# A change to a kernel

A Trainium2 kernel in raw Bass. Each change is traced through the code before it is run; then its result is given, and at the end why.

## The inputs

From the reference program:

~~~python
kernel_name = 'mk_adj_ffn_d1_adj_r2_02df37'
~~~

The reference program's inputs, by name, type and shape:

~~~text
x: float32 [128, 128, 256]
adj: float32 [128, 128, 128]
L0_gnn_Wv: float32 [256, 256]
L0_gnn_bv: float32 [256]
L0_gnn_aw: float32 [512, 1]
L0_gnn_ab: float32 [1]
L0_gnn_Wk: float32 [3, 256, 256]
L0_gnn_bk: float32 [3, 256]
L0_ffn_switch_w: float32 [16, 256]
L0_ffn_switch_b: float32 [16]
L0_ffn_expert_w: float32 [16, 256, 256]
L0_ffn_expert_b: float32 [16, 256]
~~~

## The kernel

This version passes the check below. Parts that the changes do not touch are left out, as marked.

~~~python
from contextlib import ExitStack
import concourse.bass as bass
from concourse import mybir
P = 128
ALU = mybir.AluOpType
ACT = mybir.ActivationFunctionType
F32 = mybir.dt.float32
F32R = mybir.dt.float32r
BF16 = mybir.dt.bfloat16
U32 = mybir.dt.uint32
I32 = mybir.dt.int32
AX_X = mybir.AxisListType.X
EPS = 1e-5
ROW_EPS = 1e-12
SLOPE = 0.2
CAPACITY_FACTOR = 1.2
BODY = 16
G = 4
FILL_AT = 1
NOWHERE = 1.0e6
LAG_X1 = 2
LAG_XFT = 3
LAG_ROUTE = 7
LAG_OUT = 10
LEAD_STATS = 7
LEAD_X0 = 2
LEAD_XT = 1
FIRST_STEP = 4
LAG_TILE = 16
REST = 2
def graph_then_experts(nc, x, adj, WvT, bv, aw, ab, Wk, bk, swT, sb_, ewT, eb, out):
    B, N, D = x.shape
    KT = D // P
    E = swT.shape[1]
    TOK = B * N
    CAP = int(CAPACITY_FACTOR * TOK / E)
    TILES = P * E
    TOP = E * CAP + E - 1
    ROWS = E * (P + CAP)
    TILE_U = E * P
    ROW = D + 4
    NMR, RSTD, PROB, TOKEN = D, D + 1, D + 2, D + 3
    NV = 4
    W0C = D + NV
    PASSES = B // BODY
    RB, RI, RY = 4, 8, 8
    EPP = 2
    NB = BODY // G
    NG = B // G
    WOVEN = B + 1 - FIRST_STEP * G - LAG_TILE
    STEPPED = (NG - FIRST_STEP) * G
    LASTS = 2 * E - 1
    NT = STEPPED + LASTS
    assert N == P and Wk.shape[0] == 3 and B % BODY == 0 and G == 4
    rowbuf = nc.dram_tensor("rowbuf", [ROWS, ROW], F32, kind="Internal").ap()
    parts = nc.dram_tensor("parts", [2, E, D], F32R, kind="Internal").ap()
    with ExitStack() as ctx:
        def sb(name, shape, dt=F32):
            return ctx.enter_context(nc.sbuf_tensor(name, shape, dt))
        def psum(name):
            return ctx.enter_context(nc.psum_tensor(name, [P, 512], F32))
        def sem(name):
            return ctx.enter_context(nc.semaphore(name))
        ps_z0 = [psum("ps_z0a"), psum("ps_z0b")]
# ... lines 65 to 73 left out
        onesf = sb("onesf", [P, P])
        steps_bf = sb("steps_bf", [P, P], BF16)
        before_bf = sb("before_bf", [P, P], BF16)
        two_ones = sb("two_ones", [P, P], F32R)
        rev = sb("rev", [P, G, E])
        swb = sb("swb", [P, E])
        sw = sb("sw", [P, KT, E])
# ... lines 81 to 96 left out
        lent_b = sb("lent_b", [P, 3 * D])
        bkr = lent_b[:].rearrange("p (k d) -> p k d", k=3)
        bias = sb("bias", [P, D])
        hb = sb("hb", [P, 2, D])
        ebr = sb("ebr", [E, D])
        ebh = sb("ebh", [E, D], F32R)
        ebl = sb("ebl", [E, D], F32R)
        ebp = sb("ebp", [P, E * D], F32R)
        ewr = sb("ewr", [P, EPP, KT, D])
        ewh = sb("ewh", [P, E, KT, D], F32R)
        ewl = sb("ewl", [P, E, KT, D], F32R)
        xin = sb("xin", [P, BODY, D])
        ain = sb("ain", [P, BODY, N])
        rows = sb("rows", [P, BODY, ROW])
        rin = sb("rin", [P, RI, ROW])
# ... lines 112 to 119 left out
        xth = sb("xth", [P, RB, D], F32R)
        xtl = sb("xtl", [P, RB, D], F32R)
# ... lines 122 to 132 left out
        st2 = sb("st2", [P, 2, 6])
        mv2 = sb("mv2", [P, 2 * G, 2])
# ... lines 135 to 157 left out
        tab_exp = sb("tab_exp", [P, NT], U32)
# ... lines 159 to 180 left out
        d_w = sem("d_w")
        s_hb = sem("s_hb")
        d_eb = sem("d_eb")
        d_ebp = sem("d_ebp")
        s_eb = sem("s_eb")
        s_ebz = sem("s_ebz")
        d_ew = [sem(f"d_ew{q}") for q in range(EPP)]
        d_x = [sem(f"d_x{q}") for q in range(NB)]
        d_a = [sem(f"d_a{q}") for q in range(NB)]
        d_fill = sem("d_fill")
        d_scat = [sem(f"d_scat{q}") for q in range(NB)]
# ... lines 192 to 194 left out
        s_pc = sem("s_pc")
# ... lines 196 to 221 left out
        s_x1 = sem("s_x1")
        s_st2 = sem("s_st2")
        s_mv2 = sem("s_mv2")
# ... lines 225 to 241 left out
        s_odw = sem("s_odw")
# ... lines 243 to 246 left out
        s_tab = sem("s_tab")
# ... lines 248 to 252 left out
        b_y = sem("b_y")
# ... lines 254 to 257 left out
        def phase_a(eng, slot_fn, first, last):
            def run(it, lo, hi):
                for k in range(lo, hi):
                    slot_fn(it, k)
            run(0, first, BODY)
            for it in range(1, PASSES - 1):
                run(it, 0, BODY)
            run(PASSES - 1, 0, BODY + last)
        def valid(it, rel):
            return not isinstance(it, int) or 0 <= it * BODY + rel < B
        def ge(eng, s, value):
            if not isinstance(value, int) or value > 0:
                eng.wait_ge(s, value)
        def alone(eng):
            eng.sem_inc(s_passed, 1)
        def bat(it, rel):
            return it * NB + rel // G
        def xr(i):
            return 2 + i % 2 if i < WOVEN else i % RB
        def before_in(i):
            return max((j for j in range(max(0, i - RB), i) if xr(j) == xr(i)), default=-1)
        def step_of(i):
            return min(i // G, STEPPED // G) + 1
        def woven(it, k):
            i = it * BODY + k - FIRST_STEP * G - LAG_TILE
            return i if 0 <= i < WOVEN else None
        def tailed(it, k):
            i = it * BODY + k - (B + 1 + REST) + WOVEN
            return i if i >= WOVEN else None
        fill = rin[:, RI - 1, :]
        ewh_f = ewh[:].rearrange("p e t f -> p (e t f)")
        ewl_f = ewl[:].rearrange("p e t f -> p (e t f)")
        ewr_f = ewr[:].rearrange("p e t f -> p (e t f)")
        EW = KT * D
        def piece_at(it, k):
            m = it * BODY + k - 1
            return m if 0 <= m < E * KT else None
        def piece(w, m):
            return w[:, m * D:(m + 1) * D]
        def staged(m):
            return ewr_f[:, m % (EPP * KT) * D:(m % (EPP * KT) + 1) * D]
        @block.sync
        def _(sp):
# ... lines 301 to 303 left out
            def load(c, q):
                sp.dma_start(xin[:, q * G:(q + 1) * G, :], xd[c]).then_inc(d_x[q], 16)
                sp.dma_start(ain[:, q * G:(q + 1) * G, :], ad[c]).then_inc(d_a[q], 16)
            def load_expert(e):
                if e >= EPP:
                    sp.wait_ge(s_ewl, (e - EPP + 1) * KT)
                sp.dma_start(ewr[:, e % EPP], ewT[e].rearrange("(t p) f -> p t f", p=P)).then_inc(d_ew[e % EPP], 16)
            sp.dma_start(xin[:, 0:G, :], xd[0]).then_inc(d_x[0], 16)
            sp.dma_start(wvt, WvT.rearrange("(t p) d -> p t d", p=P)).then_inc(d_v, 16)
            sp.dma_start(awt[:], aw.rearrange("p (h t) -> p h t", h=2)).then_inc(d_v, 16)
            sp.dma_start(bvt[:], bv).then_inc(d_v, 16)
            sp.dma_start(abt[:], ab.rearrange("(a o) -> a o", a=1).to_broadcast([P, 1])).then_inc(d_v, 16)
            sp.dma_start(bkr, bk.rearrange("(a k) d -> a k d", a=1).to_broadcast([P, 3, D])).then_inc(d_w, 16)
            for kt in range(KT):
                ks = slice(kt * P, (kt + 1) * P)
                sp.dma_start(w12r[:, kt, 0:D], Wk[2, ks, :]).then_inc(d_w, 16)
                sp.dma_start(w12r[:, kt, D:2 * D], Wk[1, ks, :]).then_inc(d_w, 16)
                sp.dma_start(w0r[:, kt, 0:D], Wk[0, ks, :]).then_inc(d_w, 16)
            sp.dma_start(xin[:, G:2 * G, :], xd[1]).then_inc(d_x[1], 16)
            sp.dma_start(ain[:, 0:G, :], ad[0]).then_inc(d_a[0], 16)
            sp.dma_start(swb[:], sb_.rearrange("(a o) -> a o", a=1).to_broadcast([P, E])).then_inc(d_w, 16)
            sp.dma_start(sw[:], swT.rearrange("(t p) e -> p t e", p=P)).then_inc(d_w, 16)
            sp.dma_start(ain[:, G:2 * G, :], ad[1]).then_inc(d_a[1], 16)
            sp.dma_start(ebr[:], eb).then_inc(d_eb, 16)
            load(2, 2)
            load_expert(0)
            for q in range(3, NB):
                load(q, q)
            load_expert(1)
            sp.wait_ge(s_eb, 2)
            sp.dma_start(parts[0].bitcast(F32), ebh[:].bitcast(F32)).then_inc(d_ebp, 16)
            sp.dma_start(parts[1].bitcast(F32), ebl[:].bitcast(F32)).then_inc(d_ebp, 16)
            sp.wait_ge(d_ebp, 32)
            sp.wait_ge(s_ebz, 1)
            sp.dma_start(ebp[0:2, :].bitcast(F32), parts.rearrange("r e d -> r (e d)").bitcast(F32)).then_inc(d_ebp, 16)
            def store(c):
                sp.wait_ge(s_odw, (c + 1) * G)
                par = c % 2
                sp.dma_start(outd[c], od[:, par * G:(par + 1) * G, :]).then_inc(d_out[par], 16)
            def load_tile(i):
                if i >= RI:
                    sp.wait_ge(b_fin, i - RI + 1)
                first = sp.value_load(tab_row[0:1, i:i + 1], min_val=0, max_val=TOP)
                sp.dma_start(rin[:, i % RI, :], rowbuf[bass.ds(first, P, E), :]).then_inc(d_row[i % RI], 16)
            def load_step(c):
                sp.wait_ge(d_scat[c % NB], 16 * G * (c // NB + 1))
                if c == FIRST_STEP:
                    sp.wait_ge(d_fill, 16)
                if c >= FIRST_STEP:
                    sp.wait_ge(s_tab, c - FIRST_STEP + 1)
                    for i in range((c - FIRST_STEP) * G, (c - FIRST_STEP + 1) * G):
                        load_tile(i)
            for c in range(NG + 3):
# ... lines 357 to 362 left out
                if c + NB < NG:
                    sp.wait_ge(s_x1, (c + 1) * G)
                    load(c + NB, c % NB)
                if 2 * c + 4 < E:
                    load_expert(2 * c + 4)
                if 2 <= c < NG + 2:
                    store(c - 2)
            sp.wait_ge(s_tab, NG - FIRST_STEP + 1)
            for i in range(STEPPED, NT):
                load_tile(i)
            for par in range(2):
                sp.wait_ge(d_out[par], 16 * (B // G // 2))
            for r in range(RY):
                sp.wait_ge(b_sc[r], 16 * len(range(r, NT, RY)))
        @block.gpsimd
        def _(pool):
            pool.memset(fill, 0.0).then_inc(s_pc, 1)
            pool.wait_ge(s_pc, 1)
            pool.memset(rin[:, RI - 1, TOKEN:ROW], NOWHERE).then_inc(s_fill, 1)
            pool.memset(onesf[:], 1.0).then_inc(s_pc, 1)
            pool.memset(steps_bf[:], float(E)).then_inc(s_pc, 1)
            pool.memset(mhalf[:], -0.5).then_inc(s_pc, 1)
            pool.memset(cvec[:], 0.0).then_inc(s_pc, 1)
            pool.memset(w0r[:, :, D:W0C], 0.0).then_inc(s_pc, 1)
            pool.memset(two_ones[:].bitcast(F32), 0.0).then_inc(s_pc, 1)
            pool.wait_ge(s_pc, 7)
            pool.memset(two_ones[0:2, :].bitcast(F32), 1.0).then_inc(s_pc, 1)
            pool.affine_select(ident[:], onesf[:], pattern=[[1, P]], compare_op=ALU.is_equal, fill=0.0,
                               base=0, channel_multiplier=-1).then_inc(s_pc, 1)
            pool.affine_select(before_bf[:], steps_bf[:], pattern=[[1, P]], compare_op=ALU.is_gt, fill=0.0,
                               base=0, channel_multiplier=-1).then_inc(s_pc, 1)
            pool.iota(rev[:], pattern=[[0, G], [-1, E]], base=E, channel_multiplier=0,
                      allow_small_or_imprecise_dtypes=True).then_inc(s_pc, 1)
            pool.iota(pos[:, 1, G * E:(G + 1) * E], pattern=[[1, E]], base=0, channel_multiplier=0,
                      allow_small_or_imprecise_dtypes=True).then_inc(s_pc, 1)
            pool.iota(rows[:, 0:G, TOKEN], pattern=[[P, G]], base=0, channel_multiplier=1,
                      allow_small_or_imprecise_dtypes=True).then_inc(s_tok, 1)
            def slot_fn(it, k):
                g = k + LEAD_X0
                if valid(it, g):
                    q = g // G % 2
                    if g % G == 0:
                        pool.wait_ge(s_ve1, bat(it, g) + 1)
                        pool.tensor_tensor(r1[:, q, :], ve1[:, q, :], mhalf[:], ALU.pow).then_inc(s_r1, 1)
                        pool.wait_ge(s_r1, bat(it, g) + 1)
                    ge(pool, s_x0t, it * BODY + g - 1)
                    alone(pool)
                    pool.tensor_scalar(x0[:, g % 2, :], xin[:, g % BODY, :], nm1[:, q, g % G:g % G + 1],
                                       r1[:, q, g % G:g % G + 1], ALU.add, ALU.mult).then_inc(s_x0, 1)
                i = woven(it, k - 1)
                if i is not None:
                    scatter(i)
                g = k - LAG_X1 - G
                if g % G == 0 and valid(it, g):
                    r = g % BODY
                    pool.wait_ge(s_ve2, bat(it, g) + 1)
                    pool.tensor_tensor(rows[:, r:r + G, RSTD], ve2[:, g // G % 2, :], mhalf[:],
                                       ALU.pow).then_inc(s_r2, 1)
                g = k - LAG_OUT
                if valid(it, g):
                    r = g % BODY
                    b2 = g // G % 2
                    i = b2 * G + g % G
                    if it * BODY + g == 0:
                        pool.wait_ge(d_fill, 16)
                        alone(pool)
                    if g % G == 0:
                        pool.wait_ge(s_slot, bat(it, g) + 1)
                        if not (isinstance(it, int) and it == 0 and g == 0):
                            pool.wait_ge(s_tok, bat(it, g))
                            alone(pool)
                            rp = (r - G) % BODY
                            pool.tensor_scalar(rows[:, r:r + G, TOKEN], rows[:, rp:rp + G, TOKEN],
                                               float(G * P), None, ALU.add).then_inc(s_tok, 1)
                        pool.wait_ge(s_tok, bat(it, g) + 1)
                        alone(pool)
                    pool.indirect_dma_start(
                        out=rowbuf, out_offset=bass.IndirectOffsetOnAxis(ap=idx[:, i:i + 1], axis=0),
                        in_=rows[:, r, :], in_offset=None, bounds_check=last_row, oob_is_err=False,
                    ).then_inc(d_scat[r // G], 16)
                if it * BODY + k > B:
                    i = tailed(it, k)
                    if i is not None and i > WOVEN:
                        scatter(i - 1)
            def scatter(i):
                c = min(i // G + FIRST_STEP, NG - 1)
                if i % G == 0 and i <= STEPPED - G:
                    if i == 0:
                        for b in range(c):
                            pool.wait_ge(d_out[b % 2], 16 * (b // 2 + 1))
                    pool.wait_ge(d_out[c % 2], 16 * (c // 2 + 1))
                pool.wait_ge(b_fin, i + 1)
                pool.indirect_dma_start(
                    out=out.rearrange("g n d -> (g n) d"),
                    out_offset=bass.IndirectOffsetOnAxis(ap=tok[:, i % RY:i % RY + 1], axis=0),
                    in_=yo[:, i % RY, :], in_offset=None, bounds_check=top_row, oob_is_err=False,
                ).then_inc(b_sc[i % RY], 16)
            pool.iota(done[:], pattern=[[1, E]], base=0, channel_multiplier=0,
                      allow_small_or_imprecise_dtypes=True).then_inc(s_tk, 1)
            pool.iota(most[:], pattern=[[1, E]], base=E * CAP, channel_multiplier=0,
                      allow_small_or_imprecise_dtypes=True).then_inc(s_tk, 1)
            pool.iota(nth[:], pattern=[[TILE_U, LASTS]], base=0, channel_multiplier=0,
                      allow_small_or_imprecise_dtypes=True).then_inc(s_tk, 1)
            pool.iota(p16[:], pattern=[[0, 1]], base=0, channel_multiplier=E,
                      allow_small_or_imprecise_dtypes=True).then_inc(s_tk, 1)
            pool.memset(ones_e[:], 1.0).then_inc(s_tk, 1)
            pool.memset(full[:], 0).then_inc(s_tk, 1)
# ... lines 470 to 473 left out
            pool.iota(step_u[:, :, E - 1], pattern=[[TILE_U, LASTS]], base=TILE_U, channel_multiplier=0,
                      allow_small_or_imprecise_dtypes=True).then_inc(s_tk, 1)
            last_row = pool.to_reg(ROWS - 1)
            top_row = pool.to_reg(TOK - 1)
            pool.memset(ebp[:].bitcast(F32), 0.0).then_inc(s_ebz, 1)
            pool.wait_ge(s_pc, 12)
            phase_a(pool, slot_fn, -LEAD_X0, LAG_OUT)
            for i in range(WOVEN + LAG_OUT - REST - 2, NT):
                scatter(i)
        @block.scalar
        def _(act):
# ... lines 485 to 487 left out
            def slot_fn(it, k):
                g = k + LEAD_XT
                gx = k - LAG_XFT
                if it == 0 and k == FILL_AT:
                    act.dma_start(rowbuf[0:E * P].rearrange("(p o) r -> p o r", o=E),
                                  fill.rearrange("p (o r) -> p o r", o=1).to_broadcast([P, E, ROW])).then_inc(d_fill, 16)
                if valid(it, g):
                    act.wait_ge(s_x0t, it * BODY + g + 1)
                    act.copy(xth[:, g % 2, :], ps_xt[:, 0:D]).then_inc(s_x0h, 1)
                if valid(it, gx):
                    act.wait_ge(s_xft, it * BODY + gx + 1)
# ... lines 499 to 559 left out
            def norm(i):
                act.wait_ge(d_row[i % RI], 16 * (i // RI + 1))
                ge(act, b_xt, before_in(i) + 1)
                if i == WOVEN:
                    act.wait_ge(s_x0t, B)
                act.activation(x0[:, xr(i), :], rin[:, i % RI, 0:D], ACT.Identity, bias=rin[:, i % RI, NMR:NMR + 1],
                               scale=rin[:, i % RI, RSTD:RSTD + 1]).then_inc(b_xf, 1)
            def high(i):
                act.wait_ge(b_xt, i + 1)
                src = ps_tile if i < WOVEN else ps_bx[i % 3]
                act.copy(xth[:, xr(i), :], src[:, 0:D]).then_inc(b_hi, 1)
            def tile(i):
                if i + 2 < NT:
                    high(i + 2)
                if i + 3 < NT:
                    norm(i + 3)
# ... lines 576 to 579 left out
        def _(dve):
            vc = [0]
            def link(ins):
                vc[0] += 1
                ins.then_inc(s_vc, 1)
                dve.wait_ge(s_vc, vc[0])
            def set_up():
                dve.wait_ge(d_w, 16 * (3 * KT + 3))
                link(dve.tensor_tensor(bias[:], bkr[:, 0, :], bkr[:, 1, :], ALU.add))
                link(dve.tensor_tensor(bias[:], bias[:], bkr[:, 2, :], ALU.add))
                dve.wait_ge(s_wh, 1)
                link(dve.tensor_tensor(w12l[:], w12r, w12h[:].bitcast(F32), ALU.subtract))
                dve.wait_ge(s_pe0, 1)
                for kt in range(KT):
# ... lines 594 to 598 left out
                link(dve.tensor_tensor(csum[:, 0:1], cjs[:, 0:1], cjs[:, 1:2], ALU.add))
                link(dve.tensor_tensor(cvec[:, 1:2], csum[:, 0:1], abt[:], ALU.add))
                link(dve.tensor_scalar(cvec[:, 2:3], cvec[:, 1:2], SLOPE, None, ALU.mult))
            def expert_biases(it, k):
                if isinstance(it, int) and it == 0 and k == 0:
                    dve.wait_ge(d_eb, 16)
                    dve.tensor_copy(ebh[:], ebr[:]).then_inc(s_eb, 1)
                if isinstance(it, int) and it == 0 and k == 1:
                    dve.wait_ge(s_eb, 1)
                    dve.tensor_tensor(ebl[:], ebr[:], ebh[:].bitcast(F32), ALU.subtract).then_inc(s_eb, 1)
            def slot_fn(it, k):
                def n(rel):
                    return it * BODY + rel + 1
                def step(lag):
                    c, rest = divmod(it * BODY + k - lag, G)
                    return c if rest == 0 and FIRST_STEP <= c < NG - 1 else None
# ... lines 615 to 622 left out
                g = k - LAG_X1
                if valid(it, g):
                    dve.wait_ge(s_tz1, n(g))
                    if g > 1 or it > 0:
                        dve.wait_ge(s_x1, it * BODY + g - 1)
                    dve.tensor_tensor(hb[:, g % 2, :], ps_z0[g % 2][:, 0:D], bias[:], ALU.add).then_inc(s_hb, 1)
                i = woven(it, k - 1)
                if i is not None:
                    finish(i)
                g = k - LAG_X1
                if valid(it, g):
                    r = g % BODY
                    if g % G == 0:
                        ge(dve, d_scat[r // G], it * 16 * G + 16 * G * (g // BODY))
                        ge(dve, s_odw, it * BODY + g - BODY + G)
                    dve.wait_ge(s_hb, n(g))
                    dve.scalar_tensor_tensor(rows[:, r, 0:D], hb[:, g % 2, :], 0.0, xin[:, r, :], ALU.max,
                                             ALU.add).then_inc(s_x1, 1)
                if routes:
                    scaled_logits(it, gr)
                if places:
# ... lines 644 to 647 left out
                if valid(it, g):
# ... lines 649 to 651 left out
                    dve.tensor_tensor(xtl[:, g % 2, :], ps_xt[:, 0:D], xth[:, g % 2, :].bitcast(F32),
                                      ALU.subtract).then_inc(s_x0l, 1)
                if counts is not None:
                    backlog(counts)
# ... lines 656 to 666 left out
                    probability(it, gp)
                if completes:
                    dropped(it, gf)
                g = k - LAG_X1
                if valid(it, g):
                    dve.wait_ge(s_x1, n(g))
                    dve.bn_stats(st2[:, g % 2, :], rows[:, g % BODY, 0:D]).then_inc(s_st2, 1)
                if routes:
                    top_logit(it, gr)
                if counts is not None:
                    whole_tiles(counts)
                g = k
                if valid(it, g):
                    dve.wait_ge(s_z0, n(g))
                    dve.tensor_tensor(svs[:, g % 2, :], ps_z0[g % 2][:, D:W0C], cvec[:], ALU.add).then_inc(s_sv, 1)
                if counts is not None:
                    running(counts)
# ... lines 684 to 688 left out
                    differences(it, gr)
                if completes:
                    default_factors(it, gf)
                g = k - LAG_X1
                if valid(it, g):
                    dve.wait_ge(s_st2, n(g))
                    alone(dve)
                    dve.bn_aggr(mv2[:, g % (2 * G), :], st2[:, g % 2, :]).then_inc(s_mv2, 1)
                g = k + LEAD_STATS - 1
                if valid(it, g):
                    dve.wait_ge(s_st1, n(g))
                    alone(dve)
                    dve.bn_aggr(mv1[:, g % (2 * G), :], st1[:, g % 2, :]).then_inc(s_mv1, 1)
                if counts is not None:
                    starts(counts)
# ... lines 704 to 711 left out
                if valid(it, g):
                    if g % G == 0:
                        dve.wait_ge(d_x[g % BODY // G], 16 * it + 16 * (g // BODY) + 16)
                    dve.bn_stats(st1[:, g % 2, :], xin[:, g % BODY, :]).then_inc(s_st1, 1)
                if counts is not None:
                    rises(counts)
# ... lines 718 to 721 left out
                if m is not None:
                    dve.wait_ge(s_ewh, m + 1)
                    dve.tensor_tensor(piece(ewl_f, m), staged(m), piece(ewh_f, m).bitcast(F32),
                                      ALU.subtract).then_inc(s_ewl, 1)
                if counts is not None:
                    steps(counts)
                if routes:
                    first_candidate(it, gr)
                g = k
                c = g % 2
                if valid(it, g):
                    dve.wait_ge(s_e, n(g))
                    dve.tensor_tensor(em[:, c, :], e1[:, c, :], e2[:, c, :], ALU.max).then_inc(s_em, 1)
                if routes:
                    one_hot(it, gr)
                if places:
                    positions(it, gp)
                if valid(it, g):
# ... lines 740 to 742 left out
                    dve.tensor_tensor_reduce(al[:, c, :], ain[:, g % BODY, :], em[:, c, :], 1.0, ROW_EPS,
                                             ALU.mult, ALU.add, rs[:, c:c + 1]).then_inc(s_al, 1)
                if places:
                    own_positions(it, gp)
                if valid(it, g):
                    dve.wait_ge(s_al, n(g))
                    dve.reciprocal(ri[:, c:c + 1], rs[:, c:c + 1]).then_inc(s_ri, 1)
                if places:
                    own_rows(it, gp)
                if valid(it, g):
                    dve.wait_ge(s_ri, n(g))
                    dve.tensor_scalar(tm[:, c, :], al[:, c, :], ri[:, c:c + 1], None, ALU.mult).then_inc(s_tm, 1)
                expert_biases(it, k)
                s = it * BODY + k
                if s == B + REST:
                    for i in range(2):
# ... lines 759 to 766 left out
            NRO = 11
            def over_experts(v):
                return v.rearrange("p (g o) -> p g o", o=1).to_broadcast([P, G, E])
            def per_expert(v):
                return v.rearrange("p (g e) -> p g e", e=E)
            def centred():
                dve.wait_ge(s_sws, 1)
                dve.scalar_tensor_tensor(
                    swc[:], ps_log[:, 2 * G * E:2 * G * E + E].rearrange("p (o e) -> p o e", o=1)
                    .to_broadcast([P, KT, E]), -1.0 / D, sw[:], ALU.mult, ALU.add).then_inc(s_swc, 1)
            def scaled_logits(it, g):
                b = bat(it, g)
                r = g % BODY
                dve.wait_ge(s_log, b + 1)
                dve.wait_ge(s_r2, b + 1)
                dve.tensor_tensor(lg[:], per_expert(ps_log[:, g // G % 2 * G * E:(g // G % 2 + 1) * G * E]),
                                  over_experts(rows[:, r:r + G, RSTD]), ALU.mult).then_inc(s_lgr, 1)
            def add_bias(it, g):
                b = bat(it, g)
                dve.wait_ge(s_lgr, b + 1)
                dve.tensor_tensor(lg[:], lg[:], swb[:].rearrange("p (o e) -> p o e", o=1).to_broadcast([P, G, E]),
                                  ALU.add).then_inc(s_lgb, 1)
            def top_logit(it, g):
                dve.wait_ge(s_lgb, bat(it, g) + 1)
                dve.tensor_reduce(mx[:], lg[:], AX_X, ALU.max).then_inc(s_ro, 1)
            def differences(it, g):
                dve.wait_ge(s_ro, bat(it, g) * NRO + 1)
                dve.tensor_tensor(df[:], lg[:], over_experts(mx[:]), ALU.subtract).then_inc(s_df, 1)
            def candidates(it, g):
                dve.wait_ge(s_df, bat(it, g) + 1)
                dve.scalar_tensor_tensor(wr[:], df[:], 0.0, rev[:], ALU.is_equal, ALU.mult).then_inc(s_ro, 1)
            def first_candidate(it, g):
                dve.wait_ge(s_ro, bat(it, g) * NRO + 2)
                dve.tensor_reduce(mr[:], wr[:], AX_X, ALU.max).then_inc(s_ro, 1)
            def one_hot(it, g):
                dve.wait_ge(s_ro, bat(it, g) * NRO + 3)
                dve.tensor_tensor(oh[:, g // G % 2], rev[:], over_experts(mr[:]), ALU.is_equal).then_inc(s_oh, 1)
            def sum_probs(it, g):
                dve.wait_ge(s_ex, bat(it, g) + 1)
                dve.tensor_reduce(sx[:], ex[:], AX_X, ALU.add).then_inc(s_ro, 1)
            def probability(it, g):
                r = g % BODY
                dve.wait_ge(s_ro, bat(it, g) * NRO + 4)
                dve.reciprocal(rows[:, r:r + G, PROB], sx[:]).then_inc(s_ro, 1)
            def positions(it, g):
                b2 = g // G % 2
                dve.wait_ge(s_pre, bat(it, g) + 1)
                if not isinstance(it, int) or g + it * BODY > 0:
                    dve.wait_ge(s_pos, bat(it, g))
                dve.tensor_tensor(
                    per_expert(pos[:, b2, :]), per_expert(ps_t[:, 2 * P:2 * P + (G + 1) * E]),
                    pos[:, 1 - b2, G * E:(G + 1) * E].rearrange("p (o e) -> p o e", o=1)
                    .to_broadcast([P, G + 1, E]), ALU.add).then_inc(s_pos, 1)
            def own_positions(it, g):
                b2 = g // G % 2
                dve.wait_ge(s_pos, bat(it, g) + 1)
                dve.wait_ge(s_oh, bat(it, g) + 1)
                dve.tensor_tensor(sel[:], oh[:, b2], per_expert(pos[:, b2, 0:G * E]), ALU.mult).then_inc(s_ro, 1)
            def own_rows(it, g):
                dve.wait_ge(s_ro, bat(it, g) * NRO + 6)
                dve.tensor_reduce(slot[:], sel[:], AX_X, ALU.add).then_inc(s_ro, 1)
            def fields(it, g):
                r = g % BODY
                return bat(it, g), g // G % 2, r, rows[:, r:r + G, :]
            def norm_field(it, g):
                b, b2, r, f = fields(it, g)
                dve.wait_ge(s_r2, b + 1)
                dve.tensor_tensor(f[:, :, NMR], nm2[:, b2, :], f[:, :, RSTD], ALU.mult).then_inc(s_ro, 1)
            def dropped(it, g):
                b, b2, r, f = fields(it, g)
                dve.wait_ge(s_ro, b * NRO + 7)
                dve.tensor_scalar(far[:], slot[:], float(E * CAP), NOWHERE, ALU.is_ge, ALU.mult).then_inc(s_ro, 1)
                dve.tensor_tensor(pr[:], f[:, :, PROB], f[:, :, RSTD], ALU.mult).then_inc(s_ro, 1)
            def default_factors(it, g):
                b, b2, r, f = fields(it, g)
                ge(dve, s_odw, it * BODY + g - G)
                dve.wait_ge(s_ro, b * NRO + 8)
                dve.tensor_tensor(oc[:, b2, :], f[:, :, PROB], f[:, :, NMR], ALU.mult).then_inc(s_ro, 1)
                dve.wait_ge(s_ro, b * NRO + 10)
                dve.tensor_scalar(oa[:, b2, :], pr[:], 1.0, None, ALU.add)
            def row_of_token(it, g):
                b, b2, r, f = fields(it, g)
                ge(dve, d_scat[(r // G - 2) % NB], it * 16 * G + 16 * G * ((g // G - 2) // NB + 1))
                dve.scalar_tensor_tensor(idx[:, b2 * G:(b2 + 1) * G], far[:], float(E * P), slot[:], ALU.add,
                                         ALU.add).then_inc(s_slot, 1)
            NPK = 12
            def by_tile(v, n):
                return v.rearrange("p (t o) -> p t o", o=1).to_broadcast([P, n, E])
            def by_expert(v, n):
                return v.rearrange("p (o e) -> p o e", o=1).to_broadcast([P, n, E])
            def count_of(c):
                return pos[:, c % 2, G * E:(G + 1) * E]
            def after(c, n):
                dve.wait_ge(s_pick, (c - FIRST_STEP) * NPK + n)
            def backlog(c):
                dve.wait_ge(s_pos, c + 1)
                if c == FIRST_STEP:
                    dve.wait_ge(s_tk, 10)
                else:
                    after(c, 0)
                dve.scalar_tensor_tensor(left[:], count_of(c), float(TOP), done[:], ALU.min,
                                         ALU.subtract).then_inc(s_pick, 1)
            def whole_tiles(c):
                after(c, 1)
                dve.tensor_scalar(full[:, 1:1 + E], left[:], -TILE_U, None, ALU.bitwise_and).then_inc(s_pick, 1)
            def running(c):
                after(c, 2)
                dve.tensor_tensor_scan(upto[:], ones_e[:], full[:], 0.0, ALU.mult, ALU.add).then_inc(s_pick, 1)
            def starts(c):
                after(c, 3)
                dve.tensor_tensor(start[:, 0:E], done[:], upto[:, 0:E], ALU.subtract).then_inc(s_pick, 1)
            def passed(c):
                dve.tensor_tensor(past[:, 0:G, :], by_expert(upto[:, 1:1 + E], G), by_tile(nth[:, 0:G], G),
                                  ALU.is_gt).then_inc(s_pick, 1)
            def rises(c):
                after(c, 4)
                dve.tensor_tensor(rise[:], start[:, 0:E], start[:, 1:1 + E], ALU.subtract).then_inc(s_pick, 1)
            def steps(c):
                after(c, 6)
                dve.tensor_tensor(pick[:, 0:G, :], step_u[:, 0:G, :], by_expert(rise[:], G),
                                  ALU.add).then_inc(s_pick, 1)
            def picked(c):
                after(c, 7)
                dve.tensor_tensor(pick[:, 0:G, :], pick[:, 0:G, :], past[:, 0:G, :], ALU.mult).then_inc(s_pick, 1)
            def tile_rows(c):
                after(c, 8)
                i = (c - FIRST_STEP) * G
                with nc.allow_low_precision(reason="whole numbers, summed in float32 and below 2**24"):
                    dve.tensor_reduce(tab_row[:, i:i + G], pick[:, 0:G, :], AX_X, ALU.add).then_inc(s_pick, 1)
            def tile_experts(c):
                after(c, 9)
                i = (c - FIRST_STEP) * G
                dve.tensor_scalar(tab_exp[:, i:i + G], tab_row[:, i:i + G], E - 1, None,
                                  ALU.bitwise_and).then_inc(s_tab, 1)
            def reached(c):
                dve.scalar_tensor_tensor(want[:], start[:, 0:E], float(G * TILE_U), done[:], ALU.add,
                                         ALU.max).then_inc(s_pick, 1)
            def limits(c):
                dve.tensor_tensor(have[:], full[:, 1:1 + E], done[:], ALU.add).then_inc(s_pick, 1)
            def advanced(c):
                after(c, 11)
                dve.tensor_tensor(done[:], want[:], have[:], ALU.min).then_inc(s_pick, 1)
# ... lines 909 to 922 left out
            def last_tiles():
                def link(n, ins):
                    ins.then_inc(s_pick, 1)
                    after(NG, n)
# ... lines 927 to 945 left out
                link(17, dve.tensor_scalar(mask[:], over[:], p16[:, 0:1], float(TOK), ALU.subtract, ALU.mult))
                dve.tensor_scalar(tab_exp[:, STEPPED:NT], tab_row[:, STEPPED:NT], E - 1, None,
                                  ALU.bitwise_and).then_inc(s_tab, 1)
            def low(i):
                dve.wait_ge(b_hi, i + 1)
                src = ps_tile if i < WOVEN else ps_bx[i % 3]
                dve.tensor_tensor(xtl[:, xr(i), :], src[:, 0:D], xth[:, xr(i), :].bitcast(F32),
                                  ALU.subtract).then_inc(b_lo, 1)
            def finish(i):
                c, r = i % RY, i % RI
                src = ps_tile[:, D:2 * D] if i < WOVEN else ps_by[i % 2][:, 0:D]
                dve.wait_ge(b_y, i + 1)
                ge(dve, b_sc[c], 16 * (i // RY))
                if i < STEPPED:
                    dve.tensor_copy(tok[:, c:c + 1], rin[:, r, TOKEN:ROW])
                else:
                    dve.tensor_tensor(tok[:, c:c + 1], rin[:, r, TOKEN:ROW], mask[:, i - STEPPED:i - STEPPED + 1],
                                      ALU.max)
                dve.scalar_tensor_tensor(yo[:, c, :], src, rin[:, r, PROB:PROB + 1],
                                         rin[:, r, 0:D], ALU.mult, ALU.add).then_inc(b_fin, 1)
            def tile(i):
                if i + 2 < NT:
                    low(i + 2)
                finish(i)
            dve.wait_ge(s_pc, 12)
            dve.wait_ge(d_v, 16 * 4)
            for t in range(KT):
                link(dve.tensor_scalar(bvb[:, t, :], onesf[:], bvt[:, t:t + 1], None, ALU.mult))
# ... lines 974 to 980 left out
        def _(pe):
# ... lines 982 to 987 left out
            for t in range(KT):
                mm = pe.matmul(ps_set[:, 2 * KT:2 * KT + 2], bvb[:, t, :], awt[:, :, t],
                               start=(t == 0), stop=(t == KT - 1))
            mm.then_inc(s_pe0, 1)
            def product(psum_out, part, lhs_h, lhs_l, rhs_h, rhs_l, start=False, stop=False):
                return pe.matmul(psum_out, lhs_l if part == 2 else lhs_h, rhs_l if part == 1 else rhs_h,
                                 start=start, stop=stop, skip_group_check=True)
            PARTS = [(part, t) for part in range(3) for t in range(KT)]
            def slot_fn(it, k):
                def n(rel):
                    return it * BODY + rel + 1
                c = k % 2
                def times_w(psum_out, w_h, w_l, steps, stop):
                    for part, t in steps:
                        ts = slice(t * P, (t + 1) * P)
                        mm = product(psum_out, part, xth[:, c, ts], xtl[:, c, ts], w_h[:, t, :], w_l[:, t, :],
                                     start=(part == 0 and t == 0), stop=stop and (part, t) == PARTS[-1])
                    return mm
# ... lines 1006 to 1097 left out
            def turn(i):
                if i < WOVEN:
                    ge(pe, b_fin, i)
                else:
                    pe.wait_ge(b_lo, i - 2)
                if i == WOVEN:
                    pe.wait_ge(s_z1, B)
                    pe.wait_ge(b_fin, WOVEN)
                pe.wait_ge(b_xf, i + 1)
                dst = ps_tile if i < WOVEN else ps_bx[i % 3]
                for t in range(KT):
                    mm = pe.transpose(dst[:, t * P:(t + 1) * P], x0[:, xr(i), t * P:(t + 1) * P], ident[:])
                mm.then_inc(b_xt, 1)
            def expert(i):
                if i == 0:
                    pe.wait_ge(d_ebp, 48)
                    pe.wait_ge(s_ewl, E * KT)
                if i == WOVEN:
                    pe.wait_ge(s_hb, B)
                if i >= WOVEN + 2:
                    pe.wait_ge(b_fin, i - 1)
                pe.wait_ge(s_tab, step_of(i))
                e = pe.value_load(tab_exp[0:1, i:i + 1], min_val=0, max_val=E - 1)
                pe.wait_ge(b_lo, i + 1)
                y = ps_tile[:, D:2 * D] if i < WOVEN else ps_by[i % 2][:, 0:D]
                c = xr(i)
                for part, t in PARTS:
                    ts = slice(t * P, (t + 1) * P)
                    w = bass.ds(e * EW + t * D, D)
                    product(y, part, xth[:, c, ts], xtl[:, c, ts], ewh_f[:, w], ewl_f[:, w],
                            start=(part == 0 and t == 0))
                pe.matmul(y, two_ones[:], ebp[:, bass.ds(e * D, D)], start=False, stop=True,
                          skip_group_check=True).then_inc(b_y, 1)
            def tile(i):
                if i + 2 < NT:
                    turn(i + 2)
                expert(i)
# ... lines 1135 to 1137 left out
def kernel(x, adj, L0_gnn_Wv, L0_gnn_bv, L0_gnn_aw, L0_gnn_ab, L0_gnn_Wk, L0_gnn_bk, L0_ffn_switch_w,
# ... lines 1139 to 1151 left out
    for name, a in ins.items():
        a = np.ascontiguousarray(a)
        arrays[f"in_{name}"] = a
        args.append(nc.dram_tensor(f"in_{name}", a.shape, mybir.dt.from_np(a.dtype), kind="ExternalInput").ap())
    out = nc.dram_tensor("out_0", list(x.shape), mybir.dt.float32, kind="ExternalOutput").ap()
# ... lines 1157 to 1160 left out
~~~

## The check

Each version is built for the chip and then run in the instruction-level simulator with its race detector on. The run must end, and the outputs must be finite and agree with the reference within bounds. A version can fail by a data race, a semaphore race, a deadlock, NaN or inf, wrong values, a read of memory that it has not written, or a refusal by the build. The simulator fills memory that was never written with NaN and refuses most reads of bytes that still belong to an earlier tile.

## Change 1, to the kernel above

~~~diff
--- before.py
+++ after.py
@@ -27,6 +27,7 @@
 LEAD_XT = 1
 FIRST_STEP = 4
 LAG_TILE = 16
+LOADED = 16
 REST = 2
 def graph_then_experts(nc, x, adj, WvT, bv, aw, ab, Wk, bk, swT, sb_, ewT, eb, out):
     B, N, D = x.shape
@@ -53,7 +54,6 @@
     NT = STEPPED + LASTS
     assert N == P and Wk.shape[0] == 3 and B % BODY == 0 and G == 4
     rowbuf = nc.dram_tensor("rowbuf", [ROWS, ROW], F32, kind="Internal").ap()
-    parts = nc.dram_tensor("parts", [2, E, D], F32R, kind="Internal").ap()
     with ExitStack() as ctx:
         def sb(name, shape, dt=F32):
             return ctx.enter_context(nc.sbuf_tensor(name, shape, dt))
@@ -74,7 +74,6 @@
         onesf = sb("onesf", [P, P])
         steps_bf = sb("steps_bf", [P, P], BF16)
         before_bf = sb("before_bf", [P, P], BF16)
-        two_ones = sb("two_ones", [P, P], F32R)
         rev = sb("rev", [P, G, E])
         swb = sb("swb", [P, E])
         sw = sb("sw", [P, KT, E])
@@ -97,11 +96,10 @@
         lent_b = sb("lent_b", [P, 3 * D])
         bkr = lent_b[:].rearrange("p (k d) -> p k d", k=3)
         bias = sb("bias", [P, D])
+        below = sb("below", [P, D])
         hb = sb("hb", [P, 2, D])
-        ebr = sb("ebr", [E, D])
-        ebh = sb("ebh", [E, D], F32R)
-        ebl = sb("ebl", [E, D], F32R)
-        ebp = sb("ebp", [P, E * D], F32R)
+        xb = sb("xb", [P, 2, D])
+        ebf = sb("ebf", [P, E * D])
         ewr = sb("ewr", [P, EPP, KT, D])
         ewh = sb("ewh", [P, E, KT, D], F32R)
         ewl = sb("ewl", [P, E, KT, D], F32R)
@@ -181,9 +179,9 @@
         d_w = sem("d_w")
         s_hb = sem("s_hb")
         d_eb = sem("d_eb")
-        d_ebp = sem("d_ebp")
-        s_eb = sem("s_eb")
-        s_ebz = sem("s_ebz")
+        s_below = sem("s_below")
+        s_xb = sem("s_xb")
+        b_row = sem("b_row")
         d_ew = [sem(f"d_ew{q}") for q in range(EPP)]
         d_x = [sem(f"d_x{q}") for q in range(NB)]
         d_a = [sem(f"d_a{q}") for q in range(NB)]
@@ -324,18 +322,12 @@
             sp.dma_start(swb[:], sb_.rearrange("(a o) -> a o", a=1).to_broadcast([P, E])).then_inc(d_w, 16)
             sp.dma_start(sw[:], swT.rearrange("(t p) e -> p t e", p=P)).then_inc(d_w, 16)
             sp.dma_start(ain[:, G:2 * G, :], ad[1]).then_inc(d_a[1], 16)
-            sp.dma_start(ebr[:], eb).then_inc(d_eb, 16)
             load(2, 2)
             load_expert(0)
             for q in range(3, NB):
                 load(q, q)
             load_expert(1)
-            sp.wait_ge(s_eb, 2)
-            sp.dma_start(parts[0].bitcast(F32), ebh[:].bitcast(F32)).then_inc(d_ebp, 16)
-            sp.dma_start(parts[1].bitcast(F32), ebl[:].bitcast(F32)).then_inc(d_ebp, 16)
-            sp.wait_ge(d_ebp, 32)
-            sp.wait_ge(s_ebz, 1)
-            sp.dma_start(ebp[0:2, :].bitcast(F32), parts.rearrange("r e d -> r (e d)").bitcast(F32)).then_inc(d_ebp, 16)
+            sp.dma_start(ebf[:], eb.rearrange("(a e) d -> a (e d)", a=1).to_broadcast([P, E * D])).then_inc(d_eb, 16)
             def store(c):
                 sp.wait_ge(s_odw, (c + 1) * G)
                 par = c % 2
@@ -384,9 +376,7 @@
             pool.memset(mhalf[:], -0.5).then_inc(s_pc, 1)
             pool.memset(cvec[:], 0.0).then_inc(s_pc, 1)
             pool.memset(w0r[:, :, D:W0C], 0.0).then_inc(s_pc, 1)
-            pool.memset(two_ones[:].bitcast(F32), 0.0).then_inc(s_pc, 1)
-            pool.wait_ge(s_pc, 7)
-            pool.memset(two_ones[0:2, :].bitcast(F32), 1.0).then_inc(s_pc, 1)
+            pool.wait_ge(s_pc, 6)
             pool.affine_select(ident[:], onesf[:], pattern=[[1, P]], compare_op=ALU.is_equal, fill=0.0,
                                base=0, channel_multiplier=-1).then_inc(s_pc, 1)
             pool.affine_select(before_bf[:], steps_bf[:], pattern=[[1, P]], compare_op=ALU.is_gt, fill=0.0,
@@ -409,6 +399,12 @@
                     alone(pool)
                     pool.tensor_scalar(x0[:, g % 2, :], xin[:, g % BODY, :], nm1[:, q, g % G:g % G + 1],
                                        r1[:, q, g % G:g % G + 1], ALU.add, ALU.mult).then_inc(s_x0, 1)
+                g = k - LAG_X1
+                if valid(it, g):
+                    residual(it, g)
+                g = k - LAG_X1 + 1
+                if valid(it, g):
+                    biased_input(it, g)
                 i = woven(it, k - 1)
                 if i is not None:
                     scatter(i)
@@ -444,6 +440,21 @@
                     i = tailed(it, k)
                     if i is not None and i > WOVEN:
                         scatter(i - 1)
+            def biased_input(it, g):
+                if it * BODY + g == 0:
+                    pool.wait_ge(s_below, 1)
+                ge(pool, s_x1, it * BODY + g - 1)
+                alone(pool)
+                pool.tensor_tensor(xb[:, g % 2, :], xin[:, g % BODY, :], bias[:], ALU.add).then_inc(s_xb, 1)
+            def residual(it, g):
+                r = g % BODY
+                if g % G == 0:
+                    ge(pool, d_scat[r // G], it * 16 * G + 16 * G * (g // BODY))
+                    ge(pool, s_odw, it * BODY + g - BODY + G)
+                pool.wait_ge(s_hb, it * BODY + g + 1)
+                pool.wait_ge(s_xb, it * BODY + g + 1)
+                alone(pool)
+                pool.tensor_tensor(rows[:, r, 0:D], hb[:, g % 2, :], xb[:, g % 2, :], ALU.add).then_inc(s_x1, 1)
             def scatter(i):
                 c = min(i // G + FIRST_STEP, NG - 1)
                 if i % G == 0 and i <= STEPPED - G:
@@ -475,8 +486,7 @@
                       allow_small_or_imprecise_dtypes=True).then_inc(s_tk, 1)
             last_row = pool.to_reg(ROWS - 1)
             top_row = pool.to_reg(TOK - 1)
-            pool.memset(ebp[:].bitcast(F32), 0.0).then_inc(s_ebz, 1)
-            pool.wait_ge(s_pc, 12)
+            pool.wait_ge(s_pc, 10)
             phase_a(pool, slot_fn, -LEAD_X0, LAG_OUT)
             for i in range(WOVEN + LAG_OUT - REST - 2, NT):
                 scatter(i)
@@ -587,6 +597,7 @@
                 dve.wait_ge(d_w, 16 * (3 * KT + 3))
                 link(dve.tensor_tensor(bias[:], bkr[:, 0, :], bkr[:, 1, :], ALU.add))
                 link(dve.tensor_tensor(bias[:], bias[:], bkr[:, 2, :], ALU.add))
+                dve.tensor_scalar(below[:], bias[:], -1.0, None, ALU.mult).then_inc(s_below, 1)
                 dve.wait_ge(s_wh, 1)
                 link(dve.tensor_tensor(w12l[:], w12r, w12h[:].bitcast(F32), ALU.subtract))
                 dve.wait_ge(s_pe0, 1)
@@ -599,13 +610,6 @@
                 link(dve.tensor_tensor(csum[:, 0:1], cjs[:, 0:1], cjs[:, 1:2], ALU.add))
                 link(dve.tensor_tensor(cvec[:, 1:2], csum[:, 0:1], abt[:], ALU.add))
                 link(dve.tensor_scalar(cvec[:, 2:3], cvec[:, 1:2], SLOPE, None, ALU.mult))
-            def expert_biases(it, k):
-                if isinstance(it, int) and it == 0 and k == 0:
-                    dve.wait_ge(d_eb, 16)
-                    dve.tensor_copy(ebh[:], ebr[:]).then_inc(s_eb, 1)
-                if isinstance(it, int) and it == 0 and k == 1:
-                    dve.wait_ge(s_eb, 1)
-                    dve.tensor_tensor(ebl[:], ebr[:], ebh[:].bitcast(F32), ALU.subtract).then_inc(s_eb, 1)
             def slot_fn(it, k):
                 def n(rel):
                     return it * BODY + rel + 1
@@ -623,21 +627,14 @@
                 g = k - LAG_X1
                 if valid(it, g):
                     dve.wait_ge(s_tz1, n(g))
+                    if it * BODY + g == 0:
+                        dve.wait_ge(s_below, 1)
                     if g > 1 or it > 0:
                         dve.wait_ge(s_x1, it * BODY + g - 1)
-                    dve.tensor_tensor(hb[:, g % 2, :], ps_z0[g % 2][:, 0:D], bias[:], ALU.add).then_inc(s_hb, 1)
+                    dve.tensor_tensor(hb[:, g % 2, :], ps_z0[g % 2][:, 0:D], below[:], ALU.max).then_inc(s_hb, 1)
                 i = woven(it, k - 1)
                 if i is not None:
                     finish(i)
-                g = k - LAG_X1
-                if valid(it, g):
-                    r = g % BODY
-                    if g % G == 0:
-                        ge(dve, d_scat[r // G], it * 16 * G + 16 * G * (g // BODY))
-                        ge(dve, s_odw, it * BODY + g - BODY + G)
-                    dve.wait_ge(s_hb, n(g))
-                    dve.scalar_tensor_tensor(rows[:, r, 0:D], hb[:, g % 2, :], 0.0, xin[:, r, :], ALU.max,
-                                             ALU.add).then_inc(s_x1, 1)
                 if routes:
                     scaled_logits(it, gr)
                 if places:
@@ -667,10 +664,6 @@
                     probability(it, gp)
                 if completes:
                     dropped(it, gf)
-                g = k - LAG_X1
-                if valid(it, g):
-                    dve.wait_ge(s_x1, n(g))
-                    dve.bn_stats(st2[:, g % 2, :], rows[:, g % BODY, 0:D]).then_inc(s_st2, 1)
                 if routes:
                     top_logit(it, gr)
                 if counts is not None:
@@ -689,11 +682,6 @@
                     differences(it, gr)
                 if completes:
                     default_factors(it, gf)
-                g = k - LAG_X1
-                if valid(it, g):
-                    dve.wait_ge(s_st2, n(g))
-                    alone(dve)
-                    dve.bn_aggr(mv2[:, g % (2 * G), :], st2[:, g % 2, :]).then_inc(s_mv2, 1)
                 g = k + LEAD_STATS - 1
                 if valid(it, g):
                     dve.wait_ge(s_st1, n(g))
@@ -723,6 +711,10 @@
                     dve.wait_ge(s_ewh, m + 1)
                     dve.tensor_tensor(piece(ewl_f, m), staged(m), piece(ewh_f, m).bitcast(F32),
                                       ALU.subtract).then_inc(s_ewl, 1)
+                g = k - LAG_X1
+                if valid(it, g):
+                    dve.wait_ge(s_x1, n(g))
+                    dve.bn_stats(st2[:, g % 2, :], rows[:, g % BODY, 0:D]).then_inc(s_st2, 1)
                 if counts is not None:
                     steps(counts)
                 if routes:
@@ -744,6 +736,12 @@
                                              ALU.mult, ALU.add, rs[:, c:c + 1]).then_inc(s_al, 1)
                 if places:
                     own_positions(it, gp)
+                g = k - LAG_X1
+                if valid(it, g):
+                    dve.wait_ge(s_st2, n(g))
+                    alone(dve)
+                    dve.bn_aggr(mv2[:, g % (2 * G), :], st2[:, g % 2, :]).then_inc(s_mv2, 1)
+                g = k
                 if valid(it, g):
                     dve.wait_ge(s_al, n(g))
                     dve.reciprocal(ri[:, c:c + 1], rs[:, c:c + 1]).then_inc(s_ri, 1)
@@ -752,7 +750,6 @@
                 if valid(it, g):
                     dve.wait_ge(s_ri, n(g))
                     dve.tensor_scalar(tm[:, c, :], al[:, c, :], ri[:, c:c + 1], None, ALU.mult).then_inc(s_tm, 1)
-                expert_biases(it, k)
                 s = it * BODY + k
                 if s == B + REST:
                     for i in range(2):
@@ -946,15 +943,31 @@
                 link(17, dve.tensor_scalar(mask[:], over[:], p16[:, 0:1], float(TOK), ALU.subtract, ALU.mult))
                 dve.tensor_scalar(tab_exp[:, STEPPED:NT], tab_row[:, STEPPED:NT], E - 1, None,
                                   ALU.bitwise_and).then_inc(s_tab, 1)
+            at = {}
+            def experts_of(i):
+                if i == 0:
+                    dve.wait_ge(d_eb, 16)
+                if i < STEPPED and i % G == 0 or i >= STEPPED and (i - STEPPED) % LOADED == 0:
+                    dve.wait_ge(s_tab, step_of(i))
+                    m = G if i < STEPPED else min(LOADED, NT - i)
+                    _, at_i = nc.values_load_multi_w_load_instructions(
+                        tab_exp[0:1, i:i + m], [mybir.EngineType.DVE], min_val=0, max_val=E - 1)
+                    for j in range(m):
+                        at[i + j] = at_i[j]
             def low(i):
                 dve.wait_ge(b_hi, i + 1)
                 src = ps_tile if i < WOVEN else ps_bx[i % 3]
                 dve.tensor_tensor(xtl[:, xr(i), :], src[:, 0:D], xth[:, xr(i), :].bitcast(F32),
                                   ALU.subtract).then_inc(b_lo, 1)
+                experts_of(i)
+                own = rin[:, i % RI, :]
+                dve.scalar_tensor_tensor(own[:, 0:D], ebf[:, bass.ds(at.pop(i) * D, D)], own[:, PROB:PROB + 1],
+                                         own[:, 0:D], ALU.mult, ALU.add).then_inc(b_row, 1)
             def finish(i):
                 c, r = i % RY, i % RI
                 src = ps_tile[:, D:2 * D] if i < WOVEN else ps_by[i % 2][:, 0:D]
                 dve.wait_ge(b_y, i + 1)
+                dve.wait_ge(b_row, i + 1)
                 ge(dve, b_sc[c], 16 * (i // RY))
                 if i < STEPPED:
                     dve.tensor_copy(tok[:, c:c + 1], rin[:, r, TOKEN:ROW])
@@ -967,7 +980,7 @@
                 if i + 2 < NT:
                     low(i + 2)
                 finish(i)
-            dve.wait_ge(s_pc, 12)
+            dve.wait_ge(s_pc, 10)
             dve.wait_ge(d_v, 16 * 4)
             for t in range(KT):
                 link(dve.tensor_scalar(bvb[:, t, :], onesf[:], bvt[:, t:t + 1], None, ALU.mult))
@@ -1110,7 +1123,6 @@
                 mm.then_inc(b_xt, 1)
             def expert(i):
                 if i == 0:
-                    pe.wait_ge(d_ebp, 48)
                     pe.wait_ge(s_ewl, E * KT)
                 if i == WOVEN:
                     pe.wait_ge(s_hb, B)
@@ -1124,10 +1136,9 @@
                 for part, t in PARTS:
                     ts = slice(t * P, (t + 1) * P)
                     w = bass.ds(e * EW + t * D, D)
-                    product(y, part, xth[:, c, ts], xtl[:, c, ts], ewh_f[:, w], ewl_f[:, w],
-                            start=(part == 0 and t == 0))
-                pe.matmul(y, two_ones[:], ebp[:, bass.ds(e * D, D)], start=False, stop=True,
-                          skip_group_check=True).then_inc(b_y, 1)
+                    mm = product(y, part, xth[:, c, ts], xtl[:, c, ts], ewh_f[:, w], ewl_f[:, w],
+                                 start=(part == 0 and t == 0), stop=(part, t) == PARTS[-1])
+                mm.then_inc(b_y, 1)
             def tile(i):
                 if i + 2 < NT:
                     turn(i + 2)
~~~

### Trace

1. The hunks, in order.
 - `LOADED = 16` is new. DRAM `parts` and SBUF `two_ones` go.
 - `ebr`, `ebh`, `ebl`, `ebp` go. `below`, `xb`, `ebf` come.
 - Semaphores `d_ebp`, `s_eb`, `s_ebz` go. `s_below`, `s_xb`, `b_row` come.
 - Sync: the round trip through `parts` goes, and one broadcast DMA fills `ebf` on `d_eb`.
 - Pool: three memsets go, the `s_pc` waits become 6 and 10, and `residual` and `biased_input` are added.
 - Vector: `below` in `set_up`; `hb` becomes a max; the `rows` write leaves; `bn_stats` and `bn_aggr` of `st2`/`mv2` move later; `expert_biases` goes; `low` loads expert indices and updates `rin`; `finish` waits `b_row`.
 - Tensor: the bias matmul and the `d_ebp` wait go; `b_y` moves to the last product.

2. Space. `ps_tile[:, D:2 * D]` in a 512-column bank bounds D by 256. Removed per partition, at D=256: 512 + 3·1024 = 3584 bytes, since small-partition tensors still reserve their bytes everywhere. Added: `below` 1024 and `xb` 2048, so 3072. `ebf` replaces `ebp` at equal size. The sum shrinks by 512 bytes, and the semaphore count is unchanged.

3. Is `s_pc` counted right? fill 1, `onesf` 2, `steps_bf` 3, `mhalf` 4, `cvec` 5, `w0r` 6, `ident` 7, `before_bf` 8, `rev` 9, `pos` 10. The wait at 6 covers the sources of both `affine_select`s, and 10 is the exact total. Any `s_pc` wait in the left-out scalar or tensor lines is not visible.

4. The algebra. Old: max(z+b, 0) + x. New: max(z, −b) + (x + b). If z > −b this is z+b+x, otherwise −b+x+b = x. These agree up to fp32 rounding, a tiny perturbation that could matter only at a near tie of the router.

5. `below` and `bias`. The second add into `bias` is `link`ed, so it has completed before `below` is issued, and `s_below` 1 covers both for Pool. Can Pool's wait at slot 1 (`g = k - 1 = 0`) block what `set_up` needs? `cvec` from `set_up` is used by `svs` of token 0 at slot 0, and DVE work before that needs Pool's x0 for token 0, issued at slot −2. The call itself is left out, but the data use puts it before Pool slot 1's wait matters. `below` is also issued ahead of the `s_wh` wait.

6. `xb`. Slot k on Pool does `residual(k-2)`, then `biased_input(k-1)`. Token 5 at slot 6 waits `s_x1` ≥ 4, so token 3, the last user of `xb[:, 1]`, is finished. Tokens 0 and 1 have no wait and need none. `xin` is loaded: Pool's `x0` for that token came three slots earlier, behind `s_ve1`, which rests on statistics taken after `d_x`.

7. Reload of `xin`/`ain`. `load(c + NB)` waits `s_x1` ≥ 4(c+1). `s_x1` is now Pool's, raised after waits on `s_xb` and `s_hb`, so the `xb` read is finished. The `ain` read of token g is at DVE slot g, before `hb` of g at slot g+2. Both orders hold through completed increments.

8. `hb`. DVE writes token g after `s_x1` ≥ g−1, so `residual(g-2)` has read the slot. Pool waits `s_hb` ≥ g+1. Its operands are one PSUM and one SBUF input on VectorE. Pool's `residual` reads only SBUF, which matters because the Trainium skill's PSUM page bars GpSimd from PSUM.

9. `rows` reuse. Token 16 (it=1, g=0): Pool waits `d_scat[0]` ≥ 64 and `s_odw` ≥ 4. The scatters of tokens 0..3 were issued at Pool slots 10..13, and this wait stands at slot 18; the next increments of that semaphore come at slot 26, after the wait in Pool order. DVE lost its own `d_scat` wait, yet later writes PROB and NMR of the same rows. Is that a race? DVE's `bn_stats` waits `s_x1` for those tokens, and Pool raised it behind the scatter wait; PROB comes only after routing. The order is transitive.

10. Cycle DVE–Pool. In slot k DVE issues `hb(k-2)`, then `finish`, and later waits `s_x1` for `bn_stats`. Pool in slot k first needs x0's `s_ve1` and `s_x0t` ≥ k+1; `mv1` up to token k+5 is aggregated at DVE slot k−1. Then `residual` needs `hb`, and `scatter(i)` with its `b_fin` wait follows it. Pool's `s_slot` wait for the batch of k−10 comes after `residual` in the same slot. At i=0 (Pool slot 33) `scatter` waits output store 4, which needs `s_odw` 20 and SP's preceding `load` at `s_x1` 28; Pool has already issued residuals up to token 31. No cycle appears in the printed lines.

11. Moved statistics. `bn_stats` still precedes `bn_aggr` in each slot, and `st2[g % 2]` was read by `bn_aggr(g-2)` two slots earlier. `g = k` is restored before the reciprocal and the `tm` write. Pool's `pow` for the batch starting at k−6 needs `mv2` up to k−3, aggregated at DVE slot k−1. Where `ve2` and `nm2` are formed is left out; a DVE reader placed before the new `bn_aggr` and expecting the same slot's value would stall, but no printed line shows one.

12. `ebf`. Its source is one row of E·D elements broadcast to P partitions, the form `swb` uses. The queue before it has no wait on late work. DVE waits `d_eb` 16 at i=0, the full count, which the DMA page of the Trainium skill requires before all bytes have landed. The removed Pool memset on `s_ebz` had only `ebp` as its target.

13. Expert indices. Low(0) waits `s_tab` ≥ 1 and loads 4; low(4) reloads after 0..3 are popped. At `STEPPED` it loads min(16, NT−i) and again after 16. `at.pop(i)` therefore finds each key if `low` runs in order. `s_tab` cannot stall: `b_hi` for i already rests on `norm(i)`, on `d_row`, and on SP's wait for the same table step. Live indices are at most 16. The table values are masked by `E - 1`, so `bass.ds(at * D, D)` stays within E·D.

14. In-place `rin` update. ACT's `norm(i)` reads `rin[:, i % RI, 0:D]`. DVE writes after `b_hi` ≥ i+1, which follows `b_xt`, which follows `b_xf` of that `norm`. `finish(i)` waits `b_row` ≥ i+1. The reload of tile i+8 waits `b_fin` ≥ i+1. Slot 7 doubles as `fill`, and SP waits `d_fill` before any tile load. The value is PROB·y + (PROB·eb + x), as before. Both SBUF tensors start at partition 0, so the quadrant hang does not arise.

15. Tensor. The first product has `start`, the last has `stop` and carries `b_y`; matmuls complete in program order, so `b_y` covers all of them. No other reader of `two_ones` or `ebp` is printed.

16. Weighing. No printed line gives a fault. The riskiest new access is Pool's write of `rows[:, r, 0:D]`, closed by its own `d_scat`/`s_odw` waits and passed on to DVE by `s_x1`. What remains open is the left-out reader of `mv2`, left-out `s_pc` waits, and register use by the multi-load. The forecast is a pass.

Verdict before the run: it passes the check (chance of passing: 82 in 100).

### Result

The version passed the check. It also gave the right result on a Trainium2 chip.

## Why change 1 passed

A near version deadlocked:

~~~text
DeadlockException: Deadlock detected!
simulate(): machine quiescent with 32 timeline(s) still parked — deadlock:
  core 0 I-16334: parked on SemWait { wait: SyncWait { sync_type: semaphore, id: 147, ant_name: Some("s_tm"), wait_mode: sem_ge_imm, wait_value: Some(1), wait_reg: None }, receive_overhead_ns: 29 }
  core 0 I-2510: parked on SemWait { wait: SyncWait { sync_type: semaphore, id: 132, ant_name: Some("s_ve1"), wait_mode: sem_ge_imm, wait_value: Some(2), wait_reg: None }, receive_overhead_ns: 35 }
[cut]
~~~

From that version to this one:

~~~diff
--- before.py
+++ after.py
@@ -742,4 +742,5 @@
                     alone(dve)
                     dve.bn_aggr(mv2[:, g % (2 * G), :], st2[:, g % 2, :]).then_inc(s_mv2, 1)
+                g = k
                 if valid(it, g):
                     dve.wait_ge(s_al, n(g))
~~~

The easiest break was the variable `g` in the Vector engine's `slot_fn`. The moved `bn_aggr` block sets `g = k - LAG_X1` and now stands just ahead of the reciprocal and the `tm` write, which test `valid(it, g)` for the slot's own token. The re-added `g = k` after that block keeps them right.

The near version lacks only that line. At it=0, slots 0 and 1 then have g = -2 and -1, so `valid` is false and neither `s_ri` nor `s_tm` is raised. The first `s_tm` increment would come late in slot 2. Before that, however, stand Vector's `dve.wait_ge(s_z0, n(g))` for token 1 in slot 1 and its `dve.wait_ge(s_tz1, n(g))` for token 0 in slot 2. The producers of `s_z0` and `s_tz1` are in left-out lines and likely stand behind a wait for `tm` of token 0.

The message fits. I-16334 is parked on `s_tm` at 1, the first increment. I-2510 is parked on `s_ve1` at 2, which matches Pool's wait at slot 2 (g = 4), likely a consequence of Vector being stuck. Which engine holds I-16334 is not named. The rule comes from the code: a wait needs an increment that is not queued behind its own dependents.

The trace in hindsight. The forecast was right. Step 11 decided it with "`g = k` is restored before the reciprocal and the `tm` write"; it did not follow what happens without the line, and step 16 ranked Pool's write of `rows` as riskier. Recounted and confirmed: 3584 − 3072 = 512 bytes, the `s_pc` totals 6 and 10, `s_x1` ≥ 4 for token 5, slot 33 for `scatter(0)`, and `d_scat[0]` ≥ 64 with `s_odw` ≥ 4 for token 16.

Steps 3, 5 and 11 rested partly on left-out lines (other `s_pc` waits, the `set_up` call, the `mv2` readers). The simulator pass settles that these neither deadlock nor race there, and that the multi-load builds. The chip run gave the right result.

To carry over. When a block that reassigns a shared index such as `g` is moved within a slot function, check each later `valid(it, g)` test for the value it now sees, and compute at the first slots which semaphore increments would be skipped or delayed behind a wait on the same queue.
